# A change to a kernel

A Trainium2 kernel in raw Bass. Each change is traced through the code before it is run; then its result is given, and at the end why.

## The inputs

From the reference program:

~~~python
kernel_name = 'mk_decoder_postln_d2_seqx_r8_5cd9e2'
~~~

The reference program's inputs, by name, type and shape:

~~~text
x: float32 [32, 64, 128]
ctx_1024: float32 [32, 64, 128]
L0_attn_ln1_g: float32 [128]
L0_attn_ln1_b: float32 [128]
L0_attn_ln2_g: float32 [128]
L0_attn_ln2_b: float32 [128]
L0_attn_W1: float32 [128, 512]
L0_attn_b1: float32 [512]
L0_attn_W2: float32 [512, 128]
L0_attn_b2: float32 [128]
L0_xattn_Wq: float32 [128, 128]
L0_xattn_bq: float32 [128]
L0_xattn_Wk: float32 [128, 128]
L0_xattn_bk: float32 [128]
L0_xattn_Wv: float32 [128, 128]
L0_xattn_bv: float32 [128]
L0_xattn_Wo: float32 [128, 128]
L0_xattn_bo: float32 [128]
L0_ffn_wg: float32 [128, 8]
L0_ffn_w1: float32 [8, 128, 512]
L0_ffn_b1: float32 [8, 512]
L0_ffn_w2: float32 [8, 512, 128]
L0_ffn_b2: float32 [8, 128]
L1_attn_W_write: float32 [128, 128]
L1_attn_W_read: float32 [128, 128]
L1_attn_decay: float32 []
L1_attn_log_alpha: float32 []
L1_xattn_w: float32 [128]
L1_xattn_u: float32 [128]
L1_ffn_attention_mask: float32 [4, 1, 512, 512]
L1_ffn_position_ids: int32 [4, 512]
L1_ffn_router_w: float32 [128, 1]
L1_ffn_router_b: float32 [1]
L1_ffn_wq: float32 [128, 128]
L1_ffn_wk: float32 [128, 128]
L1_ffn_wv: float32 [128, 128]
L1_ffn_wo: float32 [128, 128]
L1_ffn_w1: float32 [128, 512]
L1_ffn_w2: float32 [512, 128]
L1_ffn_ln1: float32 [128]
L1_ffn_ln2: float32 [128]
~~~

## The kernel

This version passes the check below. Parts that the changes do not touch are left out, as marked.

~~~python
from contextlib import ExitStack
import numpy as np
import concourse.bass as bass
from concourse import mybir
F32 = mybir.dt.float32
BF16 = mybir.dt.bfloat16
I32 = mybir.dt.int32
ALU = mybir.AluOpType
ACT = mybir.ActivationFunctionType
AX = mybir.AxisListType.X
B, S, D = 32, 64, 128
T = B * S
P = 128
NT = T // P
NQ = NT // 4
H, HD = 16, 8
# ... lines 17 to 19 left out
E, TOPK = 8, 2
CAP = TOPK * ((T + E - 1) // E)
CT = CAP // P
LN_EPS = 1e-5
# ... lines 24 to 27 left out
BPS = P // KEEP
NS = B // BPS
BT = NT // NS
VW = 2 * (HD + 1)
def constants():
    p = np.arange(P)
    pos, seq = p % S, p // S
    k = np.arange(S)
    c = {}
    c["ident"] = np.eye(P)
    c["band"] = np.where(np.abs(pos[:, None] - k[None, :]) <= 32, 0.0, NEG)
    W = 16
# ... lines 40 to 45 stand in the diff
    c["earlier_row"] = p[:, None] < p[None, :]
    c["ones"] = np.ones((P, P))
    c["fold"] = pos[:, None] == k[None]
# ... lines 49 to 58 left out
    c["first_choice"] = np.tile(E - np.arange(E)[None], (P, 1))
    c["rank_base"] = np.tile((P * np.arange(CT))[None], (P, 1))
    c["row"] = p[:, None]
    c["tile_from_1"] = np.tile(1 + np.arange(TOPK * NT)[None], (P, 1))
    c["spare"] = P + TOPK * T + P * np.arange(E * CT)[None] + p[:, None]
    c["slot_base"] = KEEP * ((2 * np.arange(NT)[None] + seq[:, None]) % BPS) + 1
    sp, sk = p % 64, k
    c["slot_block"] = np.where((sp[:, None] // KEEP == sk[None] // KEEP) & (sk[None] % KEEP < NSEL), 0.0, NEG)
    c["inv_freq"] = np.tile((1.0 / np.float32(10000.0) ** (np.arange(0, HD, 2, dtype=np.float32) / np.float32(HD)))[None], (P, 1))
    c["scan_carry"] = np.tile((np.arange(2 * NT) > 0)[None], (P, E))
    at, cols = {}, []
    n = 0
    first = ("ident", "band", "window", "npad", "pad_ceiling", "head_of_row")
    for name in [*first, *(n for n in c if n not in first)]:
        a = c[name]
        a = np.asarray(a, np.float32)
        at[name] = (n, a.shape[1])
        n += a.shape[1]
        cols.append(a)
    return at, np.ascontiguousarray(np.concatenate(cols, 1))
CONST_AT, CONST = constants()
def build(nc, io):
    with ExitStack() as ctx:
        def sb(name, shape, dt=F32):
            return ctx.enter_context(nc.sbuf_tensor(name, [P] + shape, dt))
        def sem(name):
            return ctx.enter_context(nc.semaphore(name))
        x_tok = sb("x_tok", [NT, D])
        x_side = sb("x_side", [NT, D])
        work = sb("work", [NT, D])
        xT0 = sb("xT0", [T + 1])
        xT = xT0[:, 1:T + 1]
        ctxT = sb("ctxT", [T])
        q_diag = sb("q_diag", [NT, 2, P])
# ... lines 93 to 111 left out
        mask_bf = sb("mask_bf", [2, S], BF16)
        row_index_bf = sb("row_index_bf", [P], BF16)
        rows = sb("rows", [8, D])
# ... lines 115 to 121 stand in the diff
        wg = sb("wg", [E])
        mw1 = sb("mw1", [E, F])
        mw2 = sb("mw2", [E, FC, D])
# ... lines 125 to 132 left out
        w_pos = sb("w_pos", [2, NT])
        fqkv = sb("fqkv", [3 * D])
        wqkv = sb("wqkv", [3 * D])
# ... lines 136 to 143 stand in the diff
        slot_angle = sb("slot_angle", [2, NS, 4])
        slot_trig = sb("slot_trig", [2, NS, 4])
        routing = sb("routing", [2048])
        ROUTE = {"onehot": 0, "logits": 256, "eq": 384, "gate": 512, "tot": 640, "run": 896, "at": 1152, "m0": 1408,
# ... lines 148 to 155 left out
        token_rows = nc.dram_tensor("token_rows", (T, D), F32, kind="Internal").ap()
        choice_rows = nc.dram_tensor("choice_rows", (TOPK * T + E * CAP, D), F32, kind="Internal").ap()
        def expert_x(e):
            return q_diag[:, 2 * e:2 * e + 2].rearrange("p t g n -> p (t g) n")
# ... lines 160 to 170 left out
        def rope_z(g, which, half):
            at = 3072 + g * 512 + which * 256 + half * P
            return hT_flat[:, at:at + P]
# ... lines 174 to 185 left out
        def con_at(name):
            a, n = CONST_AT[name]
            return con[:, a:a + n]
        ident = con_at("ident")
        COL = {"bq": 0, "bk": 2, "b1": 4, "u": 8, "w": 9, "ln1": 10, "ln2": 11, "router": 12, "decay": 13,
# ... lines 191 to 194 left out
        bank = ctx.enter_context(nc.psum_tensor("bank", [P, 8, 512], F32))
# ... lines 196 to 224 left out
        ATT = ("spread", "scores", "shifted", "exp", "transposed", "evacuated", "weighted", "taken", "max", "pad")
        att = {s: names(s, *ATT[:n]) for s, n in (("self", len(ATT) - 2), ("cross", len(ATT)), ("slots", len(ATT) - 2))}
        LNS = ("stats", "rstd", "y", "yT", "yT_out")
        norm_sems = names("norm", *LNS)
        ln = {s: {**norm_sems, "tiles": NT * i, "quads": NQ * i}
              for i, s in enumerate(("ln1", "ln3", "ln4", "ln5", "ln8"))}
        ln["ln2"] = {**names("norm2", "stats", "rstd"), "tiles": 0, "quads": 0}
        for s in ("ln6", "ln7"):
            ln[s] = {**names(s, *LNS), "tiles": 0, "quads": 0}
        ln["ln1"]["banks"] = ln["ln3"]["banks"] = (7,)
# ... lines 235 to 239 left out
        s_kv, s_q, s_v_free, s_k_free, s_q_free = (sem(n) for n in ("s_kv", "s_q", "s_v_free", "s_k_free", "s_q_free"))
        s_oT, s_oTs, s_wo = sem("s_oT"), sem("s_oTs"), sem("s_wo")
        s_r = names("route", "logits", "chosen", "ranks", "gap", "exp", "slots", "rows", "hot", "hot2", "found")
        s_moe = names("experts", "zeroed", "stored", "turned", "xT", "out")
        s_moe_in = [sem(f"moe_in{e}") for e in range(E)]
        s_moe_st = [sem(f"moe_placed{i}") for i in (0, 1)]
        s_lin = names("lin", "w", "w_sb", "consts", "one_plus", "scores", "masked", "v", "v_sb", "read", "taken", "gated", "added")
        s_rec = names("rec", "ready", "rates", "exp", "ekv", "sum", "tok", "taken", "scan", "exp_k")
        s_sel = names("sel", "weights", "wcol", "rows", "ranked", "sel", "half", "half_sb", "gathered", "turned", "selT", "back", "share", "kept", "out")
# ... lines 249 to 259 stand in the diff
            return bank[:, 6 + i % 2, 0:H * (HD + 1)].rearrange("p (h e) -> p h e", e=HD + 1)
        def att_spread(pool, s, n, before=None, after=None, mult=nc.gpsimd.tensor_tensor, first=0):
            hm = con_at("head_of_row")[:, None, :, None].to_broadcast([P, 2, HG, S])
            for i in range(first, n):
                if before:
                    before(i)
                if i >= 2:
                    pool.wait_ge(s["scores"], i - 1)
                mult(k_heads[:, i % 2], k_comp[:, i, :, None, :].to_broadcast([P, 2, HG, S]),
# ... lines 269 to 275 stand in the diff
                                     start=True, stop=True)
            def put_mask(bk):
                nc.tensor.matmul(bank[:, bk, :], mask_lhs, mask_of(bk // 2), start=True, stop=True)
            def scores(i):
                if have_q:
                    have_q(i)
                if seed:
# ... lines 283 to 292 left out
                for g in (0, 1):
                    for rg in (0, 1):
                        r = slice(64 * rg, 64 * rg + 64)
                        last = nc.tensor.matmul(bank[:, 2 * (i % 2) + rg, g * 256:(g + 1) * 256], q_diag[r, i, g],
# ... lines 297 to 307 left out
            def weigh(i):
                if have_v:
                    have_v(i)
                pe.wait_ge(s["evacuated"], i + 1)
                if i >= 2:
                    pe.wait_ge(s["taken"], i - 1)
                for hp in range(H // 2):
                    for b in (0, 1):
                        at = hp * P + b * S
                        last = nc.tensor.matmul(bank[b * S:(b + 1) * S, 6 + i % 2, hp * VW:(hp + 1) * VW],
                                                probsT[:, i % 2, at:at + S], v_pair[:, 2 * i + b, hp],
                                                start=True, stop=True)
                last.then_inc(s["weighted"], 1)
            keep_streaming(fill[0])
# ... lines 322 to 336 stand in the diff
        def att_act(act, s, n, pad, beside=None, also=None):
            def evac(i):
                act.wait_ge(s["transposed"], i + 1)
                if i >= 2:
                    act.wait_ge(s["weighted"], i - 1)
                nc.scalar.copy(probsT[:, i % 2], bank[:, 4:6, :].rearrange("p a n -> p (a n)")).then_inc(s["evacuated"], 1)
            for i in range(n):
                if i >= 1:
                    evac(i - 1)
                if pad:
                    act.wait_ge(s["max"], i + 1)
                    if i >= 4:
                        act.wait_ge(s["taken"], i - 3)
                    nc.scalar.activation(pad_exp[:, i % 4], neg_max0[:, i % 4], ACT.Exp).then_inc(s["pad"], 1)
                act.wait_ge(s["shifted"], i + 1)
                nc.scalar.activation(probs[:, i % 2], probs[:, i % 2], ACT.Exp).then_inc(s["exp"], 1)
                if also:
                    also(i)
            if beside:
                beside()
            evac(n - 1)
        def att_dve(dve, s, n, pad, link, also=None, beside=None):
            def step(i, j):
                if i is not None:
                    m, capped = neg_max[:, i % 2], neg_cap[:, i % 2]
                    sc = bank[:, 2 * (i % 2):2 * (i % 2) + 2, :].rearrange("p a (h k) -> p (a h) k", k=S)
                    dve.wait_ge(s["scores"], i + 1)
                    have_m = link.mark(nc.vector.tensor_reduce(m, sc, AX, ALU.max, negate=True))
                if j is not None:
                    d, r = denom[:, j % 2], r_denom[:, j % 2]
                    sums = o_view(j)[:, :, HD]
                    dve.wait_ge(s["weighted"], j + 1)
                    if pad:
                        dve.wait_ge(s["pad"], j + 1)
                        have_d = link.mark(nc.vector.scalar_tensor_tensor(
                            d, pad_exp[:, j % 4], con_at("npad"), sums, ALU.mult, ALU.add))
                    else:
                        have_r = link.mark(nc.vector.reciprocal(r, sums))
                if i is not None:
                    link.wait(have_m)
                    if pad:
                        if i >= 4:
                            dve.wait_ge(s["pad"], i - 3)
                        nc.vector.tensor_scalar(neg_max0[:, i % 4], m, 0.0, None, ALU.min).then_inc(s["max"], 1)
                        have_m = link.mark(nc.vector.tensor_scalar(capped, m, con_at("pad_ceiling"), None, ALU.min))
                        m = capped
                if j is not None and pad:
                    link.wait(have_d)
                    have_r = link.mark(nc.vector.reciprocal(r, d))
                if i is not None:
                    link.wait(have_m)
                    if i >= 2:
                        dve.wait_ge(s["transposed"], i - 1)
                    nc.vector.tensor_tensor(head_view(probs[:, i % 2]), sc, m[:, :, None].to_broadcast([P, H, S]),
                                            ALU.add).then_inc(s["shifted"], 1)
                if j is not None:
                    link.wait(have_r)
                    nc.vector.tensor_tensor(work[:, j].rearrange("p (h d) -> p h d", d=HD), o_view(j)[:, :, 0:HD],
                                            r[:, :, None].to_broadcast([P, H, HD]), ALU.mult).then_inc(s["taken"], 1)
                if also:
                    also(i if i is not None else j + 3)
            for i in range(n + 3):
                if beside and i == n + 2:
                    beside()
                step(i if i < n else None, i - 3 if i >= 3 else None)
        def ln_stats(s, t):
            def f(link):
                link(nc.vector.bn_stats(stats[:, t], work[:, t]))
                nc.vector.bn_aggr(mv[:, t], stats[:, t]).then_inc(s["stats"], 1)
            return f
        def ln_apply(dve, s, t, out):
            dve.wait_ge(s["rstd"], s["quads"] + t // 4 + 1)
            return nc.vector.tensor_scalar(out, work[:, t], mv[:, t, 0:1], rstd[:, t:t + 1], ALU.subtract, ALU.mult)
        def ln_dve(dve, s, link, head, tail, lag=8):
# ... lines 411 to 422 left out
        def rstd_of(pool, s, q, link, eps=LN_EPS):
            t = 4 * q
            pool.wait_ge(s["stats"], s["tiles"] + t + 4)
            link(nc.gpsimd.tensor_scalar(var_e[:, t:t + 4], mv[:, t:t + 4, 1], eps, None, ALU.add))
            nc.gpsimd.tensor_tensor(rstd[:, t:t + 4], var_e[:, t:t + 4], neg_half[:, t:t + 4], ALU.pow).then_inc(s["rstd"], 1)
        def ln_pool(pool, s, link, eps=LN_EPS):
            for q in range(NQ):
                rstd_of(pool, s, q, link, eps)
        def ln_pe(pe, s, quad, src, other=None):
            banks = s.get("banks", (6, 7))
            bk = banks[quad % len(banks)] if other is None else other
            if s["quads"] + quad >= len(banks):
                pe.wait_ge(s["yT_out"], s["quads"] + quad + 1 - len(banks))
            for j in range(4):
                t = 4 * quad + j
                pe.wait_ge(s["y"], s["tiles"] + t + 1)
                last = nc.tensor.transpose(bank[:, bk, j * P:(j + 1) * P], src[:, t], ident)
            last.then_inc(s["yT"], 1)
        def ln_act(act, s, quad, other=None):
            act.wait_ge(s["yT"], s["quads"] + quad + 1)
            banks = s.get("banks", (6, 7))
# ... lines 444 to 450 stand in the diff
                 (fqkv[:, :], "fqkv"), (fwo[:, :], "L1_ffn_wo"), (fw1[:, :], "L1_ffn_w1"), (fw2[:, :, :], "fw2"))
        N_W = len(LOADS) + 1
# ... lines 453 to 458 left out
        def _(sp):
            sp.dma_start(con[:, 0:CON_FIRST], io["const"][:, 0:CON_FIRST]).then_inc(s_con, 16)
            for q in range(NQ):
                sp.dma_start(k_comp[:, 4 * q:4 * q + 4], io["k_self"][:, 4 * q:4 * q + 4]).then_inc(s_k_in[q], 16)
                sp.dma_start(q_diag[:, 4 * q:4 * q + 4], io["q_self"][:, 4 * q:4 * q + 4]).then_inc(s_q_in[q], 16)
                sp.dma_start(v_pair[:, 8 * q:8 * q + 8], io["v_self"][:, 8 * q:8 * q + 8]).then_inc(s_quad_in[q], 16)
                if q == 1:
                    sp.dma_start(x_tok[:, :, :], io["x"]).then_inc(s_x, 16)
# ... lines 467 to 470 left out
            sp.dma_start(choice_rows[0:TOPK * T, :].rearrange("(n p) d -> p n d", p=P),
# ... lines 472 to 474 left out
            for q in range(NQ):
                sp.wait_ge(ln["ln4"]["y"], ln["ln4"]["tiles"] + 4 * q + 4)
                sp.dma_start(token_rows[q * 512:(q + 1) * 512, :].rearrange("(n p) d -> p n d", p=P),
                             x_tok[:, 4 * q:4 * q + 4]).then_inc(s_moe["stored"], 16)
# ... lines 479 to 481 left out
            for q in range(NQ):
                for k, dst in ((0, x_side[:, 4 * q:4 * q + 4]), (1, k_comp[:, 4 * q:4 * q + 4].rearrange("p t g s -> p t (g s)"))):
                    at = k * T + q * 512
                    sp.dma_start(dst, choice_rows[at:at + 512, :].rearrange("(n p) d -> p n d", p=P)).then_inc(s_quad_in[q], 16)
            for q in range(NQ):
# ... lines 487 to 490 left out
                sp.dma_start(io["out"][:, 4 * q:4 * q + 4], x_tok[:, 4 * q:4 * q + 4]).then_inc(s_out, 16)
# ... lines 492 to 494 left out
        def _(pool):
            link = Chain(pool, s_pool)
            tt, ts = nc.gpsimd.tensor_tensor, nc.gpsimd.tensor_scalar
# ... lines 498 to 504 left out
            def norm1(i):
# ... lines 506 to 508 left out
                if 0 <= t < NT:
                    pool.wait_ge(att["self"]["taken"], t + 1)
                    tt(work[:, t], work[:, t], x_tok[:, t], ALU.add).then_inc(s_norm1["summed"], 1)
                if i % 4 == 3 and 0 <= (i - 11) // 4 < NQ:
                    rstd_of(pool, ln["ln1"], (i - 11) // 4, link)
# ... lines 514 to 517 left out
                if i % 4 == 2 and 0 <= q < NQ:
                    own = with_b2[:, 4 * q:4 * q + 4]
                    pool.wait_ge(ln["ln1"]["y"], 4 * q + 4)
                    link(tt(own, x_side[:, 4 * q:4 * q + 4], rows[:, 0:1].to_broadcast([P, 4, D]), ALU.mult))
                    tt(own, own, rows[:, 4:5].to_broadcast([P, 4, D]), ALU.add).then_inc(s_side, 1)
                    link(tt(x_tok[:, 4 * q:4 * q + 4], x_tok[:, 4 * q:4 * q + 4], rows[:, 3:4].to_broadcast([P, 4, D]), ALU.add))
# ... lines 524 to 547 stand in the diff
                r = slice(8 * c, 8 * c + 8)
                tt(slot_hot[:, r], room_bf[:, r, :, None].to_broadcast([P, 8, E, 2 * CT]),
                   told_bf[:, r].rearrange("p n j c -> p n (j c)")[:, :, None, :].to_broadcast([P, 8, E, 2 * CT]),
# ... lines 551 to 561 left out
            for e in range(E):
                pool.wait_ge(s_moe["out"], e + 1)
                for j in range(CT):
                    at = e * CT + j
                    if e == E - 1:
                        pool.wait_ge(s_moe["out"], e + j + 1)
                    nc.gpsimd.indirect_dma_start(
                        out=choice_rows[:, :], out_offset=bass.IndirectOffsetOnAxis(ap=place[:, 1, at:at + 1], axis=0),
# ... lines 570 to 572 left out
            def add_first(q):
                pool.wait_ge(s_lin["gated"], q)
                side = x_side[:, 4 * q:4 * q + 4]
                tt(side, side, x_tok[:, 4 * q:4 * q + 4], ALU.add).then_inc(s_lin["added"], 1)
            rstd_of(pool, ln["ln5"], 0, link)
            add_first(1)
            for w in range(NQ + 2):
                if w + 1 < NQ:
                    rstd_of(pool, ln["ln5"], w + 1, link)
# ... lines 582 to 611 left out
        def _(pe):
            mm, tr = nc.tensor.matmul, nc.tensor.transpose
# ... lines 614 to 618 left out
            def turn_first(k):
                if k == 0:
                    pe.wait_ge(att["self"]["shifted"], NT - 1)
                    ln_pe(pe, ln["ln1"], 0, x_side, 1)
            att_pe(pe, att["self"], NT, ident_bf[:, :], mb(0), True,
                   lambda i: pe.wait_ge(s_q_in[i // 4], 16), lambda i: pe.wait_ge(s_quad_in[i // 4], 16),
                   turn_first, fill=(8, 2, 8))
            pe.wait_ge(att["self"]["taken"], NT)
            def project(w, src, bk, q):
                sv = src[:, q * 512:(q + 1) * 512].rearrange("p (t b s) -> p t b s", b=2, s=S)
                for g in (0, 1):
                    for rg, b in RG_B:
                        at = rg * 64 + g * 32
                        last = mm(bank[rows_of(rg, b), bk, g * 256:(g + 1) * 256], w[:, at:at + 32],
                                  sv[:, :, b, :], start=True, stop=True)
                return last
            def keys_values(q):
                if q >= 1:
                    pe.wait_ge(s_v_free, q)
                    pe.wait_ge(s_k_free, q)
                project(wk, ctxT, 5, q)
                for j in range(8):
                    at = (8 * q + j) * S
                    for h in (0, 1):
                        last = mm(bank[h * 64:(h + 1) * 64, 6, j * 64:(j + 1) * 64], ctxT[:, at:at + S],
                                  wv[:, :].rearrange("p (a h e) -> p a h e", h=2, e=HD)[:, :, h], start=True, stop=True)
                last.then_inc(s_kv, 1)
            pe.wait_ge(s_w, 16 * N_W)
            for q in range(NQ):
                pe.wait_ge(ln["ln1"]["yT_out"], q + 1)
                for f in range(FC):
                    if q >= 1:
                        pe.wait_ge(s_hT, FC * (q - 1) + f + 1)
                    mm(bank[:, f], aw1[:, f * P:(f + 1) * P], xT[:, q * 512:(q + 1) * 512], start=True, stop=True)\
                        .then_inc(s_h, 1)
# ... lines 654 to 659 stand in the diff
                for j in range(4):
                    for f in range(FC):
# ... lines 662 to 677 stand in the diff
            def logits(q):
                pe.wait_ge(ln["ln4"]["yT_out"], ln["ln4"]["quads"] + q + 1)
                for t in range(4 * q, 4 * q + 4):
                    last = mm(bank[:, 0, t * E:(t + 1) * E], xT[:, t * P:(t + 1) * P], wg[:, :], start=True, stop=True)
                return last
            def turn_out(q):
                if q >= 2:
                    pe.wait_ge(s_oTs, q - 1)
                pe.wait_ge(att["cross"]["taken"], 4 * q + 4)
# ... lines 687 to 689 left out
            def project_out(q):
                pe.wait_ge(s_oTs, q + 1)
                for j in range(4):
                    last = mm(cols4(2 + q, j), masked(q)[:, j * P:(j + 1) * P], wo[:, :], start=True, stop=True)
                last.then_inc(s_wo, 1)
            def beside(k):
                pe.wait_ge(att["cross"]["shifted"], NT - 1 + k)
                if k == 0:
                    turn_out(0)
                    turn_out(1)
# ... lines 700 to 706 stand in the diff
            turn_out(3)
            project_out(3)
            for q in range(NQ):
                ln_pe(pe, ln["ln4"], q, x_tok)
# ... lines 711 to 717 left out
            mm(bank[:, 0, 0:256], con_at("earlier_row"), oh, start=True, stop=True).then_inc(s_r["ranks"], 1)
            mm(bank[:, 1, 0:256], con_at("ones"), oh, start=True, stop=True).then_inc(s_r["ranks"], 1)
            for n in range(TOPK * NT):
# ... lines 721 to 723 left out
                last = mm(bank[:, 4, 0:E * 2 * CT], rank_hot[:, n], slot_hot[:, n].rearrange("p e c -> p (e c)"),
# ... lines 725 to 728 left out
            mm(bank[:, 2, 0:P], wcomb[:, 0:P], wcomb[:, 2 * P:3 * P], start=True, stop=True).then_inc(s_lin["w"], 1)
            pe.wait_ge(s_lin["w_sb"], 2)
            def turn_in(e):
                pe.wait_ge(s_moe_in[e], 16 * CT)
                if e >= 2:
                    pe.wait_ge(s_moe["xT"], e - 1)
# ... lines 735 to 737 left out
            def hidden(e):
                pe.wait_ge(s_moe["xT"], e + 1)
                for f in range(FC):
                    if e >= 1:
                        pe.wait_ge(s_mhT, FC * (e - 1) + f + 1)
                    mm(bank[:, f], mw1[:, e, f * P:(f + 1) * P], probs[:, e % 2, 0:512], start=True, stop=True).then_inc(s_mh, 1)
# ... lines 744 to 792 left out
            def gather_mask(q):
                pe.wait_ge(s_sel["half_sb"], q + 1)
                if q == 0:
                    pe.wait_ge(ln["ln6"]["yT_out"], NQ)
# ... lines 797 to 801 left out
            for w in range(NQ + 3):
                q = w - 3
                if q >= 0:
                    pe.wait_ge(ln["ln7"]["yT_out"], q + 1)
# ... lines 806 to 811 left out
                if q < NQ:
# ... lines 813 to 818 left out
                    pe.wait_ge(ln["ln5"]["yT_out"], ln["ln5"]["quads"] + q + 1)
                    for j in range(4):
                        at = (4 * q + j) * P
                        last = mm(cols4(0, j), xT0[:, at:at + P], xT[:, at:at + P], start=True, stop=True)
                    last.then_inc(s_lin["scores"], 1)
                    for j in range(4):
                        at = (4 * q + j) * P
# ... lines 826 to 892 left out
            pe.wait_ge(att["slots"]["taken"], NS)
# ... lines 894 to 917 left out
            for g in range(NS):
                for f in range(FC):
                    at = 1024 + f * 256 + g * P
# ... lines 921 to 930 left out
        def _(act):
            link = Chain(act, s_act)
            A, cp = nc.scalar.activation, nc.scalar.copy
            def norm1(t):
                act.wait_ge(s_norm1["shift"], t // 4 + 1)
                A(x_side[:, t], work[:, t], ACT.Identity, bias=var_e[:, t:t + 1], scale=rstd[:, t:t + 1])\
# ... lines 937 to 940 left out
            def turned1(q, other=None):
                act.wait_ge(ln["ln1"]["yT"], q + 1)
                A(xT[:, q * 512:(q + 1) * 512], bank[:, 7 if other is None else other, :], ACT.Identity, bias=col("ln1_b"),
                  scale=col("ln1_g")).then_inc(ln["ln1"]["yT_out"], 1)
# ... lines 945 to 947 left out
            att_act(act, att["self"], NT, False, first_turned, also=lambda i: i >= 12 and norm1(i - 12))
            norm1_quad(1)
            act.wait_ge(s_moe["zeroed"], 16)
            def keys_out(q):
                act.wait_ge(s_kv, q + 1)
                for g in (0, 1):
                    last = A(k_comp[:, 4 * q:4 * q + 4, g, :],
                             bank[:, 5, g * 256:(g + 1) * 256].rearrange("p (t s) -> p t s", s=S),
                             ACT.Identity, bias=cols[:, COL["bk"] + g:COL["bk"] + g + 1])
                last.then_inc(s_k_free, 1)
            for q in range(NQ):
                if q >= 2:
                    act.wait_ge(s_o, 4 * (q - 1))
                for f in range(FC):
                    act.wait_ge(s_h, FC * q + f + 1)
                    A(hT[:, q % 2, f], bank[:, f], ACT.Relu, bias=cols[:, COL["b1"] + f:COL["b1"] + f + 1]).then_inc(s_hT, 1)
                if q + 2 < NQ:
                    norm1_quad(q + 2)
# ... lines 966 to 989 stand in the diff
                ln_act(act, ln["ln4"], q)
            act.wait_ge(s_r["gap"], 1)
            A(route("e", NT), route("e", NT), ACT.Exp).then_inc(s_r["exp"], 1)
            link(A(col("t"), col("decay"), ACT.Exp, scale=-1.0))
            A(col("t3"), col("log_alpha"), ACT.Exp).then_inc(s_lin["consts"], 1)
            A(col("ed"), col("w"), ACT.Exp, scale=-1.0)
            A(col("eg"), col("w"), ACT.Exp).then_inc(s_rec["rates"], 1)
            act.wait_ge(s_lin["one_plus"], 1)
            link(A(col("log_gamma"), col("t2"), ACT.Ln))
            link(nc.scalar.mul(col("log_gamma"), col("log_gamma"), -1.0))
            A(decay[:, :], con_at("decay_steps"), ACT.Exp, scale=col("log_gamma")).then_inc(s_lin["consts"], 1)
# ... lines 1001 to 1004 left out
            def input_out(e):
# ... lines 1006 to 1008 left out
                cp(probs[:, e % 2, 0:512], bank[:, 6 + e % 2]).then_inc(s_moe["xT"], 1)
            input_out(0)
            for e in range(E):
                if e >= 2:
                    act.wait_ge(s_mo, e - 1)
                for f in range(FC):
                    act.wait_ge(s_mh, FC * e + f + 1)
                    A(hT[:, e % 2, f], bank[:, f], ACT.Relu, bias=mb1[:, e, f:f + 1]).then_inc(s_mhT, 1)
                if e + 1 < E:
                    input_out(e + 1)
            def gate(q):
                act.wait_ge(s_quad_in[q], 48)
                for t in range(4 * q, 4 * q + 4):
                    A(fetched(0, t), fetched(0, t), ACT.Copy, scale=route("m0", NT)[:, t:t + 1])
                    last = A(fetched(1, t), fetched(1, t), ACT.Copy, scale=route("m1", NT)[:, t:t + 1])
# ... lines 1024 to 1035 left out
            for w in range(NQ + 2):
# ... lines 1037 to 1051 left out
                if 0 <= q < NQ:
                    ln_act(act, ln["ln6"], q)
                    k = xT[:, q * 512:(q + 1) * 512]
                    act.wait_ge(ln["ln6"]["yT_out"], q + 1)
# ... lines 1056 to 1058 left out
                    A(seqs(rec_b(q, 2))[:, :, 2:S], seqs(k)[:, :, 1:S - 1], ACT.Exp, scale=-1.0).then_inc(s_rec["scan"], 1)
                    A(rec_b(q, 0), k, ACT.Exp).then_inc(s_rec["exp_k"], 1)
                    A(rec_b(q, 3), k, ACT.Exp, bias=col("u")).then_inc(s_rec["exp"], 1)
# ... lines 1062 to 1074 left out
            A(slot_trig[:, :, :, :], slot_angle[:, :, :, :], ACT.Sin).then_inc(s_slot["trig"], 1)
            act.wait_ge(s_slot["pe"], 2)
            cp(hT_flat[:, 512:768].rearrange("p (g n) -> p g n", g=NS), bank[:, 1:3, 2 * D:3 * D]).then_inc(s_slot["act"], 1)
            act.wait_ge(s_slot["pe"], 3)
            cp(q_diag[:, 0:NS].rearrange("p t g n -> p (t g n)"), bank[:, 3])
            cp(k_comp[:, 0:NS].rearrange("p t g n -> p (t g n)"), bank[:, 4, 0:256]).then_inc(s_slot["keys"], 1)
# ... lines 1081 to 1086 left out
            A(hT_flat[:, 1024:2048], bank[:, 1:3, :].rearrange("p a n -> p (a n)"), ACT.Gelu_apprx_tanh).then_inc(s_slot["act"], 1)
            for q in range(BY_ACT):
                act.wait_ge(s_shift, len(SHIFTS) + q + 1)
                for t in range(4 * q, 4 * q + 4):
                    last = A(x_tok[:, t], back(t), ACT.Identity, bias=var_e[:, t:t + 1], scale=rstd[:, t:t + 1])
# ... lines 1092 to 1094 left out
        def _(dve):
            link = Chain(dve, s_dve)
            tt, ts, stt, cp = nc.vector.tensor_tensor, nc.vector.tensor_scalar, nc.vector.scalar_tensor_tensor, nc.vector.tensor_copy
# ... lines 1098 to 1101 left out
            s1, told = ln["ln1"], {}
            def norm1(i):
# ... lines 1104 to 1108 left out
                if 0 <= t < NT:
                    link.wait(told[t])
                    nc.vector.bn_aggr(mv[:, t], stats[:, t]).then_inc(s1["stats"], 1)
                q = (i - 12) // 4
                if i % 4 == 0 and 0 <= q < NQ:
                    r = slice(4 * q, 4 * q + 4)
                    dve.wait_ge(s1["rstd"], q + 1)
                    stt(var_e[:, r], mv[:, r, 0], -1.0, rstd[:, r], ALU.mult, ALU.mult).then_inc(s_norm1["shift"], 1)
                if i == 14:
                    dve.wait_ge(s_w, 16 * N_W)
                    dve.wait_ge(s_x, 16)
# ... lines 1120 to 1126 stand in the diff
                for t in tiles:
                    link.wait(summed[t % 4])
                    n.append(link.mark(nc.vector.bn_stats(stats[:, t], work[:, t])))
# ... lines 1130 to 1132 left out
            def sum_quad(q):
                tiles = range(4 * q, 4 * q + 4)
                dve.wait_ge(s_side, q + 1)
                dve.wait_ge(s_o, 4 * q + 4)
                told_quad(ln["ln2"], q, [link.mark(tt(work[:, t], bank[:, 4, (t % 4) * P:(t % 4 + 1) * P],
                                                      with_b2[:, t], ALU.add)) for t in tiles])
                dve.wait_ge(ln["ln2"]["stats"], 4 * q + 4)
                return [link.mark(stt(work[:, t], work[:, t], mv[:, t, 0:1], rows[:, 2], ALU.subtract, ALU.mult)) for t in tiles]
            def second_norm(q, centred):
                tiles = range(4 * q, 4 * q + 4)
                dve.wait_ge(ln["ln2"]["rstd"], q + 1)
                n = []
                for t in tiles:
                    link.wait(centred[t % 4])
# ... lines 1147 to 1152 stand in the diff
                dve.wait_ge(s_kv, q + 1)
                for b in (0, 1):
                    r = slice(64 * b, 64 * b + 64)
                    last = tt(v_pair[r, 8 * q:8 * q + 8, :, b * (HD + 1):b * (HD + 1) + HD],
                              bank[r, 6].rearrange("p (j a e) -> p j a e", a=H // 2, e=HD),
                              rows[r, 5].rearrange("p (a h e) -> p a h e", h=2, e=HD)[:, None, :, b]
                              .to_broadcast([64, 8, H // 2, HD]), ALU.add)
# ... lines 1160 to 1177 stand in the diff
                for t in range(4 * q - 4, 4 * q):
                    ln_apply(dve, ln["ln4"], t, x_tok[:, t]).then_inc(ln["ln4"]["y"], 1)
            def v3(name):
# ... lines 1181 to 1183 left out
            link(cp(row_index_bf[:, :], con_at("row_index")))
            lg, eq = v3("logits"), v3("eq")
            first = con_at("first_choice")[:, None, :].to_broadcast([P, NT, E])
# ... lines 1187 to 1189 left out
            for k in (0, 1):
# ... lines 1191 to 1193 left out
                link(tt(eq, eq, first, ALU.mult))
# ... lines 1195 to 1203 left out
            link(ts(route("m0", NT), route("e", NT), 1.0, None, ALU.add))
            link(nc.vector.reciprocal(route("m0", NT), route("m0", NT)))
            link(tt(route("m1", NT), route("e", NT), route("m0", NT), ALU.mult))
            tot, run, at = route("tot", 256), route("run", 256), route("at", 256)
            dve.wait_ge(s_r["ranks"], 2)
            link(cp(tot.rearrange("p (e n) -> p n e", e=E), bank[:, 1, 0:256].rearrange("p (n e) -> p n e", e=E)))
            link(nc.vector.tensor_tensor_scan(run, con_at("scan_carry"), tot, 0.0, ALU.mult, ALU.add))
            link(tt(run, run, tot, ALU.subtract))
            link(tt(at.rearrange("p (n e) -> p n e", e=E), bank[:, 0, 0:256].rearrange("p (n e) -> p n e", e=E),
# ... lines 1213 to 1226 left out
            link(nc.vector.tensor_reduce(route("at", n), by_tile(2), AX, ALU.add))
# ... lines 1228 to 1240 left out
            a, late, own = route("tot", E * CT), route("run", E * CT), route("at", E * CT)
# ... lines 1242 to 1248 left out
            tt(place[:, 1], own, a, ALU.add).then_inc(s_r["slots"], 1)
            dve.wait_ge(s_lin["consts"], 1)
            link(ts(col("half_alpha"), col("t3"), 0.5, None, ALU.mult))
            ts(col("t2"), col("t"), 1.0, None, ALU.add).then_inc(s_lin["one_plus"], 1)
# ... lines 1253 to 1286 left out
            def shift(s, q):
                r = slice(4 * q, 4 * q + 4)
                dve.wait_ge(s["rstd"], s["quads"] + q + 1)
                stt(var_e[:, r], mv[:, r, 0], -1.0, rstd[:, r], ALU.mult, ALU.mult).then_inc(s_shift, 1)
            def norm(name, q):
# ... lines 1292 to 1296 left out
                for t in range(4 * q, 4 * q + 4):
                    ln_apply(dve, s, t, x_tok[:, t]).then_inc(s["y"], 1)
# ... lines 1299 to 1323 left out
            def recurrence(q):
# ... lines 1325 to 1339 left out
                tt(m, bb, xT[:, q * 512:(q + 1) * 512], ALU.add).then_inc(s_rec["sum"], 1)
            gt, tie, ge = route("gt", NT), route("tie", NT), route("ge", NT)
            def weigh(q):
                dve.wait_ge(s_sel["weights"], q + 1)
                ts(w_pos[:, 0, 4 * q:4 * q + 4], bank[:, 6, 4 * q:4 * q + 4], col("router_b"), None, ALU.add).then_inc(s_sel["wcol"], 1)
            def rank(q):
# ... lines 1346 to 1361 left out
                for t in range(4 * q, 4 * q + 4):
                    ts(sel(t), con_at("row_index"), gt[:, t:t + 1], None, ALU.is_equal).then_inc(s_sel["sel"], 1)
# ... lines 1364 to 1368 left out
                ts(ge[:, r], ge[:, r], float(NSEL), 1.0, ALU.is_gt, ALU.add).then_inc(s_sel["share"], 1)
# ... lines 1370 to 1420 left out
            ts(k, k, -1.0, float(np.pi / 2), ALU.mult, ALU.add).then_inc(s_slot["angle"], 1)
# ... lines 1422 to 1472 left out
            for q in range(BY_ACT, NQ):
                dve.wait_ge(s["rstd"], s["quads"] + q + 1)
                for t in range(4 * q, 4 * q + 4):
                    ts(x_tok[:, t], back(t), mv[:, t, 0:1], rstd[:, t:t + 1], ALU.subtract, ALU.mult).then_inc(s["y"], 1)
            end_stage(dve, 1)
def lay_out(i):
# ... lines 1479 to 1481 left out
    a["x"] = x.reshape(NT, P, D).transpose(1, 0, 2)
    xr = x.reshape(NT, 2, S, 2, 2, 32).transpose(3, 1, 5, 0, 4, 2)
    a["k_self"] = xr.reshape(P, NT, 2, S)
    k = a["k_self"].reshape(2, 2, 32, NT, 2, S)
    q = np.zeros((2, 2, 32, NT, 2, 2, S), np.float32)
    for b in (0, 1):
        q[:, b, :, :, :, b] = k[:, b]
    a["q_self"] = q.reshape(P, NT, 2, P)
    v = np.zeros((2, S, B, H // 2, 2, HD + 1), np.float32)
    for h in (0, 1):
        v[h, :, :, :, h, 0:HD] = x.reshape(B, S, H // 2, 2, HD)[:, :, :, h].transpose(1, 0, 2, 3)
        v[h, :, :, :, h, HD] = 1.0
    a["v_self"] = v.reshape(P, B, H // 2, VW)
    a["ctxT"] = c.reshape(T, D).T
    a["rows"] = np.tile(np.stack([f(n) for n in ("L0_attn_ln1_g", "L0_attn_ln1_b", "L0_attn_ln2_g", "L0_attn_ln2_b",
                                                 "L0_attn_b2", "L0_xattn_bv", "L0_xattn_bo", "L0_xattn_bo")])[None], (P, 1, 1))
    one = lambda n: np.broadcast_to(f(n).reshape(1, 1), (P, 1))
    two = lambda n: np.broadcast_to(f(n).reshape(2, 2, 32).transpose(0, 2, 1)[:, None], (2, 2, 32, 2)).reshape(P, 2)
    a["cols"] = np.concatenate([two("L0_xattn_bq"), two("L0_xattn_bk"), f("L0_attn_b1").reshape(FC, P).T,
                                f("L1_xattn_u")[:, None], f("L1_xattn_w")[:, None], f("L1_ffn_ln1")[:, None],
                                f("L1_ffn_ln2")[:, None], f("L1_ffn_router_w"), one("L1_attn_decay"),
                                one("L1_attn_log_alpha"), one("L1_ffn_router_b"),
# ... lines 1504 to 1510 stand in the diff
    a["mw2"] = f("L0_ffn_w2").reshape(E, FC, P, D).transpose(2, 0, 1, 3)
    a["mb1"] = f("L0_ffn_b1").reshape(E, FC, P).transpose(2, 0, 1)
# ... lines 1513 to 1515 left out
    m = np.zeros((2, S, 3, 2, S), np.float32)
# ... lines 1517 to 1519 left out
    a["seq_mask"] = m.reshape(P, 3, P)
    pos = f("L1_ffn_position_ids")[:, :S]
    a["pos"] = pos[np.minimum(np.arange(B), len(pos) - 1)].reshape(NT, P).T
    by_row_group = lambda w: w.reshape(D, 2, 2, 32).transpose(0, 2, 1, 3).reshape(D, D)
    a["fqkv"] = np.concatenate([by_row_group(f("L1_ffn_wq")), by_row_group(f("L1_ffn_wk")), f("L1_ffn_wv")], 1)
    a["L1_ffn_wo"], a["L1_ffn_w1"] = f("L1_ffn_wo"), f("L1_ffn_w1")
    a["fw2"] = f("L1_ffn_w2").reshape(FC, P, D).transpose(1, 0, 2)
    return {n: np.ascontiguousarray(v) for n, v in a.items()}
def kernel(**inputs):
# ... lines 1529 to 1536 left out
    return np.ascontiguousarray(np.asarray(r.results[0]["out"]).transpose(1, 0, 2)).reshape(B, S, D)
~~~

## The check

Each version is built for the chip and then run in the instruction-level simulator with its race detector on. The run must end, and the outputs must be finite and agree with the reference within bounds. A version can fail by a data race, a semaphore race, a deadlock, NaN or inf, wrong values, a read of memory that it has not written, or a refusal by the build. The simulator fills memory that was never written with NaN and refuses most reads of bytes that still belong to an earlier tile.

## Change 1, to the kernel above

~~~diff
--- before.py
+++ after.py
@@ -40,6 +40,7 @@
     ok = (k[None] <= pos[:, None]) & (k[None] >= pos[:, None] - (W - 1)) & (k[None] <= 2 * pos[:, None] - (W - 1))
     c["window"] = np.where(ok, 0.0, NEG)
     npad = np.where(pos < W - 1, np.minimum(pos + 1, W - 1 - pos), 0)
+    c["own_half"] = (p // 32 % 2)[:, None] == np.arange(2)[None]
     c["npad"] = npad[:, None]
     c["pad_ceiling"] = np.where(npad > 0, 0.0, -NEG)[:, None]
     c["head_of_row"] = ((p % 32)[:, None] // HD == np.arange(HG)[None])
@@ -115,7 +116,6 @@
         cols = sb("cols", [64])
         aw1 = sb("aw1", [F])
         aw2 = sb("aw2", [FC, D])
-        wq = sb("wq", [D])
         wk = sb("wk", [D])
         wv = sb("wv", [D])
         wo = sb("wo", [D])
@@ -136,8 +136,9 @@
         fwo = sb("fwo", [D])
         fw1 = sb("fw1", [F])
         fw2 = sb("fw2", [FC, D])
-        slot_x0 = sb("slot_x0", [NS, D])
-        slot_x = sb("slot_x", [NS, D])
+        slots_x = sb("slots_x", [2, NS, D])
+        slot_x0, slot_x = slots_x[:, 0], slots_x[:, 1]
+        wq_own = slots_x[:, :, :, :].rearrange("p a g d -> p (a g) d")
         slot_wp = sb("slot_wp", [2 * NS])
         slot_mask = sb("slot_mask", [NS, S])
         slot_s = sb("slot_s", [8])
@@ -249,11 +250,10 @@
         s_slot = names("slot", "squares", "rms", "hn", "pe", "act", "angle", "trig", "rope", "keys", "values", "mask")
         block = ctx.enter_context(nc.Block())
         RG_B = ((0, 0), (0, 1), (1, 0), (1, 1))
+        QUERY_BANKS = ((2, 3), (5, 7), (6, 7), (7, 7))
         def rows_of(rg, b):
             at = 64 * rg + 32 * b
             return slice(at, at + 32)
-        def own_q(rg, b, t, n):
-            return q_diag[rows_of(rg, b), t:t + n, :, 64 * b:64 * b + 64]
         def head_view(ap):
             return ap.rearrange("p (h k) -> p h k", k=S)
         def o_view(i):
@@ -269,7 +269,7 @@
                                         hm, ALU.mult).then_inc(s["spread"], 1)
                 if after:
                     after(i)
-        def att_pe(pe, s, n, mask_lhs, mask_of, seed, have_q=None, have_v=None, beside=None, after_first=None, fill=(0, 0, 0)):
+        def att_pe(pe, s, n, mask_lhs, mask_of, seed, have_q=None, have_v=None, beside=None, also=None, late=None, fill=(0, 0, 0)):
             def keep_streaming(n):
                 for _ in range(n):
                     nc.tensor.matmul(bank[:, 7, :], ident_bf[:, :], mask_bf[:, 0, None, :].to_broadcast([P, 8, S]),
@@ -322,15 +322,17 @@
             for i in range(n + 2):
                 if i < n:
                     scores(i)
-                if after_first and i == 0:
-                    after_first()
+                if also:
+                    also(i)
                 if i < 2:
                     keep_streaming(fill[1 + i])
                 if beside and i == n:
                     beside(0)
                 if beside and i == n + 1:
                     beside(1)
-                if i >= 2:
+                if late is not None and i == late + 1:
+                    weigh(i - 3)
+                if i >= 2 and i != late:
                     weigh(i - 2)
                 if 1 <= i <= n:
                     turn(i - 1)
@@ -444,7 +446,7 @@
             nc.scalar.copy(xT[:, quad * 512:(quad + 1) * 512],
                            bank[:, banks[quad % len(banks)] if other is None else other, :]).then_inc(s["yT_out"], 1)
         LOADS = ((rows[:, :, :], "rows"), (cols[:, 0:18], "cols"), (aw1[:, :], "L0_attn_W1"),
-                 (aw2[:, :, :], "L0_attn_W2"), (wq[:, :], "wq"), (wk[:, :], "wk"), (wv[:, :], "wv"),
+                 (aw2[:, :, :], "L0_attn_W2"), (wq_own, "wq_own"), (wk[:, :], "wk"), (wv[:, :], "wv"),
                  (wo[:, :], "wo"), (wg[:, :], "L0_ffn_wg"), (ctxT[:, :], "ctxT"), (mw1[:, :, :], "mw1"),
                  (mw2[:, :, :, :], "mw2"), (mb1[:, :, :], "mb1"), (mb2[:, :, :], "mb2"),
                  (wcomb[:, 0:2 * P], "w_read_write"), (seq_mask[:, :, :], "seq_mask"), (pos_i[:, :], "pos"),
@@ -524,24 +526,26 @@
             att_spread(pool, att["self"], NT, keys_here, norm1)
             for i in range(NT, 2 * NT):
                 norm1(i)
-            for q in range(NQ + 1):
-                if q < NQ:
-                    rstd_of(pool, ln["ln2"], q, link)
-                if q == NQ:
-                    pool.wait_ge(s_k_free, 1)
-                    att_spread(pool, att["cross"], 1)
+            for q in range(NQ):
                 if q >= 1:
                     rstd_of(pool, ln["ln3"], q - 1, link)
+                rstd_of(pool, ln["ln2"], q, link)
+                if q == 1:
+                    pool.wait_ge(s_k_free, 1)
+                if q >= 2:
+                    att_spread(pool, att["cross"], q - 1, first=q - 2)
             def cross_keys(i):
                 if i % 4 == 0:
                     pool.wait_ge(s_k_free, i // 4 + 1)
             def add_bo(i):
+                if i == 2:
+                    rstd_of(pool, ln["ln3"], NQ - 1, link)
                 q = i - 2
                 if 0 <= q < NQ:
                     pool.wait_ge(ln["ln3"]["y"], ln["ln3"]["tiles"] + 4 * q + 4)
                     tt(x_side[:, 4 * q:4 * q + 4], x_tok[:, 4 * q:4 * q + 4], rows[:, 6:7].to_broadcast([P, 4, D]),
                        ALU.add).then_inc(s_side, 1)
-            att_spread(pool, att["cross"], NT, cross_keys, add_bo, first=1)
+            att_spread(pool, att["cross"], NT, cross_keys, add_bo, first=2)
             ln_pool(pool, ln["ln4"], link)
             pool.wait_ge(s_r["rows"], 1)
             for c in range(TOPK * NT // 8):
@@ -654,6 +658,8 @@
                 if q + 1 < NQ:
                     ln_pe(pe, ln["ln1"], q + 1, x_side)
                 keys_values(q)
+                if q == NQ - 1:
+                    ln_pe(pe, ln["ln3"], 1, x_tok)
                 pe.wait_ge(s_hT, FC * q + FC)
                 if q >= 1:
                     pe.wait_ge(ln["ln2"]["stats"], 4 * q)
@@ -662,16 +668,40 @@
                         last = mm(cols4(4, j), hT[:, q % 2, f, j * P:(j + 1) * P], aw2[:, f],
                                   start=f == 0, stop=f == FC - 1)
                     last.then_inc(s_o, 1)
+                if q == NQ - 2:
+                    ln_pe(pe, ln["ln3"], 0, x_tok)
+            def half_queries(q, b):
+                sv = xT[:, q * 512:(q + 1) * 512].rearrange("p (t b s) -> p t b s", b=2, s=S)
+                for g in (0, 1):
+                    last = mm(bank[:, QUERY_BANKS[q][b], g * 256:(g + 1) * 256], wq_own[:, 2 * g + b], sv[:, :, b, :],
+                              start=True, stop=True)
+                last.then_inc(s_q, 1)
             def queries(q):
-                ln_pe(pe, ln["ln3"], q, x_tok)
-                if q >= 2:
-                    pe.wait_ge(s_q_free, q - 1)
                 pe.wait_ge(ln["ln3"]["yT_out"], ln["ln3"]["quads"] + q + 1)
-                project(wq, xT, 2 + q % 2, q).then_inc(s_q, 1)
-            for q in range(NQ - 1):
-                queries(q)
+                half_queries(q, 0)
+                half_queries(q, 1)
+            queries(0)
+            pe.wait_ge(s_k_free, NQ)
+            queries(1)
+            def late_queries(i):
+                if i == 0:
+                    pe.wait_ge(s_q_free, 4)
+                    ln_pe(pe, ln["ln3"], 2, x_tok)
+                if i == 1:
+                    queries(2)
+                if i == 2:
+                    pe.wait_ge(s_q_free, 6)
+                    ln_pe(pe, ln["ln3"], 3, x_tok)
+                if i == 3:
+                    pe.wait_ge(ln["ln3"]["yT_out"], ln["ln3"]["quads"] + NQ)
+                    half_queries(3, 0)
+                    pe.wait_ge(s_q_free, 7)
+                    half_queries(3, 1)
+                if i == 4:
+                    pe.wait_ge(s_q_free, 8)
             def cross_queries(i):
-                pe.wait_ge(s_q_free, 1 if i == 0 else NQ)
+                if i % 4 == 0:
+                    pe.wait_ge(s_q_free, 2 * (i // 4) + 2)
                 if i == 1:
                     pe.wait_ge(s_k_free, NQ)
                     pe.wait_ge(s_v_free, NQ)
@@ -700,7 +730,7 @@
                 else:
                     project_out(0)
             att_pe(pe, att["cross"], NT, ident_bf[:, :], mb(1), True, cross_queries, beside=beside,
-                   after_first=lambda: queries(NQ - 1), fill=(0, 0, 6))
+                   also=late_queries, late=3)
             project_out(1)
             turn_out(2)
             project_out(2)
@@ -966,24 +996,31 @@
                 if q + 1 < NQ:
                     turned1(q + 1)
                 keys_out(q)
-            def queries_out(q):
-                ln_act(act, ln["ln3"], q)
-                act.wait_ge(s_q, q + 1)
-                for rg, b in RG_B:
-                    r = rows_of(rg, b)
-                    for g in (0, 1):
-                        last = A(own_q(rg, b, 4 * q, 4)[:, :, g],
-                                 bank[r, 2 + q % 2, g * 256:(g + 1) * 256].rearrange("p (t s) -> p t s", s=S),
-                                 ACT.Identity, bias=cols[r, COL["bq_scaled"] + g:COL["bq_scaled"] + g + 1], scale=HD ** -0.5)
+                if q >= NQ - 2:
+                    ln_act(act, ln["ln3"], q - NQ + 2)
+            def queries_out(q, b):
+                act.wait_ge(s_q, 2 * q + b + 1)
+                for g in (0, 1):
+                    at = COL["bq_scaled"] + 2 * b + g
+                    last = A(q_diag[:, 4 * q:4 * q + 4, g, 64 * b:64 * b + 64],
+                             bank[:, QUERY_BANKS[q][b], g * 256:(g + 1) * 256].rearrange("p (t s) -> p t s", s=S),
+                             ACT.Identity, bias=cols[:, at:at + 1], scale=HD ** -0.5)
                 last.then_inc(s_q_free, 1)
-            for q in range(NQ):
-                queries_out(q)
+            for q in (0, 1):
+                for b in (0, 1):
+                    queries_out(q, b)
+            def late_queries_out(i):
+                if i in (0, 2):
+                    ln_act(act, ln["ln3"], 2 + i // 2)
+                if i in (1, 3):
+                    for b in (0, 1):
+                        queries_out(2 + i // 2, b)
             def turned_out(q):
                 act.wait_ge(s_oT, q + 1)
                 if q >= 2:
                     act.wait_ge(s_wo, q - 1)
                 cp(masked(q), bank[:, q % 2]).then_inc(s_oTs, 1)
-            att_act(act, att["cross"], NT, True, lambda: turned_out(0))
+            att_act(act, att["cross"], NT, True, lambda: turned_out(0), late_queries_out)
             for q in range(1, NQ):
                 turned_out(q)
             for q in range(NQ):
@@ -1120,7 +1157,9 @@
             att_dve(dve, att["self"], NT, False, link, norm1)
             for i in range(NT + 3, NT + 11):
                 norm1(i)
-            ts(cols[:, COL["bq_scaled"]:COL["bq_scaled"] + 2], cols[:, 0:2], HD ** -0.5, None, ALU.mult)
+            for b in (0, 1):
+                at = COL["bq_scaled"] + 2 * b
+                ts(cols[:, at:at + 2], cols[:, 0:2], con_at("own_half")[:, b:b + 1], HD ** -0.5, ALU.mult, ALU.mult)
             def told_quad(s, q, summed):
                 tiles = range(4 * q, 4 * q + 4)
                 n = []
@@ -1147,6 +1186,8 @@
                     n.append(link.mark(stt(work[:, t], work[:, t], rstd[:, t:t + 1], x_tok[:, t], ALU.mult, ALU.add)))
                 told_quad(ln["ln3"], q, n)
             def third_norm(q):
+                if q == 0:
+                    dve.wait_ge(s1["y"], NT)
                 for t in range(4 * q, 4 * q + 4):
                     ln_apply(dve, ln["ln3"], t, x_tok[:, t]).then_inc(ln["ln3"]["y"], 1)
             def values_out(q):
@@ -1160,18 +1201,23 @@
                 last.then_inc(s_v_free, 1)
             for q in range(NQ):
                 values_out(q)
-                c = sum_quad(q)
+                centred = sum_quad(q)
                 if q >= 1:
                     third_norm(q - 1)
-                second_norm(q, c)
-            third_norm(NQ - 1)
+                if q < NQ - 1:
+                    second_norm(q, centred)
+            def last_norms(i):
+                if i == 0:
+                    second_norm(NQ - 1, centred)
+                if i == 1:
+                    third_norm(NQ - 1)
             def projected(q):
                 r = slice(4 * q, 4 * q + 4)
                 dve.wait_ge(s_wo, q + 1)
                 dve.wait_ge(s_side, NQ + q + 1)
                 n = link.mark(tt(work[:, r], bank[:, 2 + q].rearrange("p (t n) -> p t n", n=P), x_side[:, r], ALU.add))
                 told_quad(ln["ln4"], q, [n] * 4)
-            att_dve(dve, att["cross"], NT, True, link, beside=lambda: projected(0))
+            att_dve(dve, att["cross"], NT, True, link, last_norms, beside=lambda: projected(0))
             for q in range(1, NQ + 1):
                 if q < NQ:
                     projected(q)
@@ -1504,7 +1550,12 @@
                                 f("L0_attn_ln1_g")[:, None], f("L0_attn_ln1_b")[:, None]], 1)
     a["L0_attn_W1"] = f("L0_attn_W1")
     a["L0_attn_W2"] = f("L0_attn_W2").reshape(FC, P, D).transpose(1, 0, 2)
-    for n, m in (("wq", "L0_xattn_Wq"), ("wk", "L0_xattn_Wk"), ("wv", "L0_xattn_Wv"), ("wo", "L0_xattn_Wo")):
+    w = f("L0_xattn_Wq").T.reshape(D, 2, 2, 32)
+    own = np.zeros((D, 2, 2, 2, 2, 32), np.float32)
+    for b in (0, 1):
+        own[:, :, b, :, b] = w.transpose(0, 2, 1, 3)
+    a["wq_own"] = own.reshape(D, 4, P)
+    for n, m in (("wk", "L0_xattn_Wk"), ("wv", "L0_xattn_Wv"), ("wo", "L0_xattn_Wo")):
         a[n] = f(m).T
     a["L0_ffn_wg"] = f("L0_ffn_wg")
     a["mw1"] = f("L0_ffn_w1").transpose(1, 0, 2)
~~~

### Trace

1. The hunks, in order.
- `c["own_half"]`: new two-column constant, inside `con`.
- `wq` (128 fp32 columns) removed. `slots_x` [2, NS, D] replaces `slot_x0` and `slot_x`, and `wq_own` is a view over it.
- `QUERY_BANKS` added, `own_q` removed.
- `att_pe`: `after_first` becomes `also(i)` on every trip; `late` delays one `weigh`.
- `LOADS`: `wq_own` replaces `wq`.
- Pool: ln3 rstd is now before ln2 rstd; cross spreads 0 and 1 move into the quad loop; the last ln3 rstd moves to `add_bo(2)`.
- PE: ln3 turns 0 and 1 go into the FFN loop. `half_queries` increments `s_q` once per half. Queries 2 and 3 move into attention through `late_queries`.
- ACT: ln3 evacuations 0 and 1 go into the FFN loop. `queries_out(q, b)` increments `s_q_free` once per half. `late_queries_out` runs inside `att_act`.
- DVE: masked `bq_scaled` (four columns), a wait on `s1["y"]`, and `last_norms` inside `att_dve`.
- `lay_out`: builds `wq_own`.

2. Weights and shapes. `cp(hT_flat[:, 512:768]...g=NS)` copies NS rows of D=128 into 256 columns, so NS = 2 and `wq_own` is [P, 4, 128], the shape of `own.reshape(D, 4, P)`. `own[:, :, b, :, b]` has axes (D, g, rg, 32), as has `w.transpose(0, 2, 1, 3)`. Index 2g+b therefore yields output partition 64rg+32b+j, which is `rows_of(rg, b)`, with zeros on the other half. The bias is masked by `own_half` = (p//32 % 2 == b), so the full-partition write into `q_diag[..., 64*b:64*b+64]` stores zeros off the diagonal. Values close. SBUF shrinks by about 500 bytes per partition.

3. `bq_scaled` now takes four columns. Its place in `COL` is in lines left out, so whether it meets another column cannot be told. The printed derived columns (`t`, `t3`, `ed` and others) are written after ln4, later than the bias is read. The two `ts` calls use one [P,1] scalar and one immediate, which is legal on the Vector engine.

4. PE and ACT in the FFN loop. Do the shared ln1/ln3 counts hold? ln3 has quads 4 and tiles 16, with the single bank 7. At PE q=2, `ln_pe(ln["ln3"], 0)` waits `yT_out` ≥ 4 (`turned1(3)`, ACT q=2) and `y` ≥ 17..20 (`third_norm(0)`, DVE q=1). The new `dve.wait_ge(s1["y"], NT)` keeps DVE increments from standing in for ACT ones. ACT issues `norm1_quad(3)` at q=1, needing nothing printed from DVE's later trips. At PE q=3, ln3 turn 1 waits `yT_out` ≥ 5 (ACT end of q=2) and `y` ≥ 24 (`third_norm(1)`, DVE q=2, after s_o ≥ 12 from PE q=2). These are all behind the waiter. Closed.

5. Pool order. At q=1, rstd ln3 0 needs `second_norm(0)`, and rstd ln2 1 needs `sum_quad(1)`; DVE runs `third_norm(0)` between `sum_quad(1)` and `second_norm(1)`, so no cycle arises. Spreads 0 and 1 write k_heads slots 0 and 1 after Pool has waited `att["self"]["taken"]` up to 16, so the self scores are over. `s_k_free` ≥ 1 covers tiles 0 to 3 of `k_comp`.

6. Last norms. DVE step 0 ends with `second_norm(3)`; Pool's `add_bo(2)` comes after spread 2, which waits scores ≥ 1, and gives rstd ln3 3; DVE step 1 ends with `third_norm(3)`. `add_bo(5)` wants `y` ≥ 32, which is after that. `work` quad 3 is read at step 1, long before `work[:, 12]` is rewritten at step 15. Closed.

7. Banks for queries 0 to 2.
- Banks 2 and 3: Relu reads are done by the wait `s_hT` ≥ 16; scores(1) reuses them after scores(0) waited `s_q_free` ≥ 2.
- Bank 5: `s_k_free` ≥ 4 precedes `queries(1)`; `turn(0)` follows `s_q_free` ≥ 4.
- Bank 7: `yT_out` ≥ 6 precedes `queries(1)`.
- Bank 6: `s_v_free` ≥ 4 in `cross_queries(1)` precedes `queries(2)`; `weigh(0)` at i=2 follows `s_q_free` ≥ 6.
All ordered.

8. Do the waits inside attention agree with ACT's place in its own loop? PE trip i runs `scores(i)`, `also(i)`, `weigh`, `turn(i - 1)`. ACT trip i runs `evac(i - 1)`, the pad exp, the exp, `also(i)`. `evac(i)` begins `act.wait_ge(s["transposed"], i + 1)`. Thus ACT's `also(i)` needs `turn(i - 1)`, which PE issues after its own `also(i)`. A PE wait in `also(i)` may therefore only need ACT work from trip i-1 or earlier.
- i=0: `s_q_free` ≥ 4 comes from `queries_out(1, 1)`, before `att_act`. Fine.
- i=1: `yT_out` ≥ 7 comes from ACT `also(0)`; trip 0 has no `evac`. Fine.
- i=2: `s_q_free` ≥ 6 comes from ACT `also(1)`, needing `evac(0)` and so `turn(0)`, issued on PE trip 1. `y` ≥ 32 comes from step 6. Fine.
- i=3: `yT_out` ≥ 8 comes from ACT `also(2)`, needing `turn(1)` on PE trip 2. Fine. `half_queries(3, 0)` then raises `s_q` to 7.
- i=3, next line: `pe.wait_ge(s_q_free, 7)`. The increments so far are two each for q = 0, 1, 2, making 6. The seventh is `queries_out(3, 0)`, called only from `late_queries_out(3)`, that is ACT `also(3)`.

9. Following i=3. ACT trip 3 starts with `evac(2)`, which waits `transposed` ≥ 3. PE reaches `turn(2)` only at the end of trip 3, after `also(3)` returns. PE waits for `s_q_free` = 7, which ACT gives only after `evac(2)`; ACT waits for `transposed` = 3, which PE gives only after that wait. Could `transposed` be 3 earlier? The body of `turn` is in the left-out lines, but it is called for 0 to n-1, `evac(i)` copies the banks that call i fills, and the count asked is i+1, so one increment per call is what fits. After `turn(1)` the count is 2. Could another instruction raise `s_q_free`? The only printed increment is in `queries_out`. The Trainium skill's architecture page says each engine has its own instruction stream and engines synchronize only through semaphores, so neither stream can pass its stalled wait.

10. The remaining places. The delayed `weigh(1)` and the wait for 8 at i=4 would protect bank 7, and by then ACT trip 3 would only need `turn(2)`; that trip is never reached. The fault arises because both halves of query 3 use bank 7 within one PE trip.

11. Weighing. Weights, bias mask, banks and norm counts close. The cycle between `pe.wait_ge(s_q_free, 7)` in `late_queries(3)` and `evac(2)` on ACT depends on program order alone, so it holds on every schedule. The unseen `COL` line is a much smaller doubt. The forecast is a deadlock in cross attention at trip 3.

Verdict before the run: it deadlocks (chance of passing: 4 in 100).

### Result

The version deadlocked.

~~~text
DeadlockException: Deadlock detected!
simulate(): machine quiescent with 16 timeline(s) still parked — deadlock:
  Core 0: PE waits for ACT, ACT waits for PE.
  Core 0: PE is stuck at I-1646 (Matmult, kernel.py:676): s_q_free (Sem179) is 6 and must be >= 7. ACT I-3276 (Activation, kernel.py:1005) would add 1, but comes 5 instructions after I-3268, where ACT is stuck; 1 more instruction would add to it.
  Core 0: ACT is stuck at I-3268 (EventSemaphore, just before kernel.py:344): cross_transposed (Sem134) is 2 and must be >= 3. PE I-1657 (Matmult, kernel.py:305) would add 1, but comes 10 instructions after I-1646, where PE is stuck; 13 more instructions would add to it.
  Core 0: SP is stuck at I-93 (DMACopy, kernel.py:479): norm_y (Sem150) is 32 and must be >= 36. ACT I-3550 (Activation, kernel.py:1069) would add 1, but comes 178 instructions after I-3268, where ACT is stuck; 39 more instructions would add to it.
  Core 0: PL is stuck at I-292 (TensorTensor, kernel.py:268): cross_scores (Sem131) is 4 and must be >= 5. PE I-1666 (Ma
~~~

## Trying a fix

Steps 8 and 9 found this cycle: the message has PE with `s_q_free` at 6 of 7 and ACT with `cross_transposed` at 2 of 3. The second half of query 3 must follow `turn(2)`, so it belongs in trip 4, before the delayed `weigh(1)` reuses bank 7.

~~~diff
--- before.py
+++ after.py
@@ -696,7 +696,7 @@
                     pe.wait_ge(ln["ln3"]["yT_out"], ln["ln3"]["quads"] + NQ)
                     half_queries(3, 0)
+                if i == 4:
                     pe.wait_ge(s_q_free, 7)
                     half_queries(3, 1)
-                if i == 4:
                     pe.wait_ge(s_q_free, 8)
             def cross_queries(i):
~~~

PE now issues `turn(2)` before it waits for 7, so ACT can finish `evac(2)` and read the first half. In `also(3)` ACT then waits `s_q` ≥ 8, which PE raises in trip 4 without needing `turn(3)`. `scores(4)` needs only earlier DVE and Pool work. The wait for 8 still guards bank 7 before `weigh(1)`. Counts and space are unchanged; the left-out `COL` line and races hidden by the deadlock are the remaining risk. Chance of passing: 87 in 100.

The patched version passed the check.

The run confirms that moving the wait for 7 and the second half to trip 4 lets the check pass; the patched version was not run on a chip. It is a cure, giving up only the second half's place in trip 3. "must follow `turn(2)`" holds only while both halves share bank 7. "needs only earlier DVE and Pool work" is false: `cross_queries(4)` also waits for ACT's `s_q_free` ≥ 4, already given; the rest of `scores(4)` is partly left out.

## Why change 1 failed

The deciding rule comes from the code's program order and the Trainium skill's architecture page: each engine has its own instruction stream, and engines synchronize only through semaphores. A wait placed ahead of the instruction that the partner needs first cannot be met.

Before the change, ACT ran `queries_out` for all four quads before `att_act`, so no `evac` of the cross attention stood ahead of them, and all of query 3 went into bank 3 with one increment. A chip would hang as well (not run).

The trace in hindsight. The forecast was right, and by the real cause. Steps 8 and 9 decided it, and they hold: PE's wait for 7 needs ACT's same-trip `also(3)`, which stands behind `evac(2)`.

Step 1 misstates two starting points: spread 0 was already in the quad loop, on its extra trip `q == NQ`, and query 3 was already in attention through `after_first`.

Step 9 inferred one increment per `turn` call from left-out lines; the counts in the message agree with that. Step 3's doubt about where `bq_scaled` lies in `COL` is not settled by the failing run, which stops before any output is compared; the patched version keeps those lines and agrees with the reference. Step 5's "up to 16" also rests partly on a left-out definition of `t`.

To carry over. When work is slipped into an existing two-engine loop through per-trip hooks, check each new wait against the partner's position in its own trip: a hook may not wait for the partner's same-trip hook if that first needs something this engine issues after its hook.
